# A change to a kernel

A Trainium2 kernel in raw Bass. Each change is traced through the code before it is run; then its result is given, and at the end why.

## The inputs

From the reference program:

~~~python
kernel_name = 'mk_flamingo_gated_d1_seqx_r4_d9bd2f'
~~~

The reference program's inputs, by name, type and shape:

~~~text
x: float32 [4, 1024, 256]
ctx_768: float32 [4, 154, 192]
g_xattn: float32 [1]
g_ffn: float32 [1]
L0_xattn_Wq: float32 [256, 1024]
L0_xattn_Wk: float32 [192, 1024]
L0_xattn_Wv: float32 [192, 1024]
L0_xattn_Wo: float32 [1024, 256]
L0_xattn_bo: float32 [256]
L0_ffn_up: float32 [8, 512, 256]
L0_ffn_gate: float32 [8, 512, 256]
L0_ffn_down: float32 [8, 256, 512]
L0_ffn_router: float32 [8, 256]
L0_ffn_w_up_s: float32 [512, 256]
L0_ffn_w_gate_s: float32 [512, 256]
L0_ffn_w_down_s: float32 [256, 512]
~~~

## The kernel

This version passes the check below. Parts that the changes do not touch are left out, as marked.

~~~python
from contextlib import ExitStack
import concourse.bass as bass
from concourse import mybir
P = 128
ALU = mybir.AluOpType
ACT = mybir.ActivationFunctionType
F32 = mybir.dt.float32
F32R = mybir.dt.float32r
I32 = mybir.dt.int32
BF16 = mybir.dt.bfloat16
AX_X = mybir.AxisListType.X
# ... lines 12 to 17 stand in the diff
    INNER = Wq.shape[1]
    PAIRS = INNER // P
    DH = P // 2
    SCALE = float(DH) ** -0.5
    NC = D // P
    KP = DC // 2
    PK = 2 * KEYS
    NB = B * Nq // BLK
    KA = (PK - P) // 2
    CH = [(0, KA), (KA, P), (KA + P, KA)]
    MID = KEYS - KA
    assert MID == DH and PAIRS == 8 and NC == 2 and Nq == 2 * BLK
    with ExitStack() as ctx:
        def sb(name, shape, dt=F32):
            return ctx.enter_context(nc.sbuf_tensor(name, shape, dt))
        def sem(name):
            return ctx.enter_context(nc.semaphore(name))
        wq = [sb(f"wq_{s}", [P, NC, INNER], F32R) for s in ("hi", "lo")]
        wk = [sb(f"wk_{s}", [KP, 2, INNER], F32R) for s in ("hi", "lo")]
        wv = [sb(f"wv_{s}", [KP, 2, INNER], F32R) for s in ("hi", "lo")]
        wo = [sb(f"wo_{s}", [P, PAIRS, D], F32R) for s in ("hi", "lo")]
        cx = [sb(f"cx_{s}", [KP, 2, KEYS + P], F32R) for s in ("hi", "lo")]
        cx_raw = sb("cx_raw", [KP, 2, KEYS + P])
        kst = [sb(f"kst_{s}", [P, PAIRS, PK], F32R) for s in ("hi", "lo")]
        VW = 3 * DH + P
        vst = [sb(f"vst_{s}", [P, PAIRS, VW], F32R) for s in ("hi", "lo")]
        qT = [sb(f"qT_{s}", [P, 4, BLK], F32R) for s in ("hi", "lo")]
        prob = sb("prob", [P, 3, TILES, PK])
        pT = [sb(f"pT_{s}", [P, 3, BLK], F32R) for s in ("hi", "lo")]
        oT = [sb(f"oT_{s}", [P, PAIRS, BLK], F32R) for s in ("hi", "lo")]
        xw = sb("xw", [P, 3, TILES, D])
# ... lines 49 to 51 left out
        tbo = sb("tbo", [P, D])
        gate = sb("gate", [P, 1])
        tg = sb("tg", [P, 1])
        nmax = sb("nmax", [P, 3, TILES, 2])
        den = sb("den", [P, 3, TILES, 2])
        rden = sb("rden", [P, 3, TILES, 2])
        st = [sb(f"st{i}", [P, TILES, 6]) for i in range(2)]
        mv = [sb(f"mv{i}", [P, TILES, 2]) for i in range(2)]
# ... lines 60 to 70 stand in the diff
        cx_in = sem("cx_in"); cx_hi = sem("cx_hi"); cx_lo = sem("cx_lo")
        kv_done = sem("kv_done"); kv_hi = sem("kv_hi"); kv_lo = sem("kv_lo")
        x_in = sem("x_in"); ln1 = sem("ln1"); xn_done = sem("xn_done"); xb_done = sem("xb_done")
        xt_done = sem("xt_done"); xt_hi = sem("xt_hi"); xt_lo = sem("xt_lo")
        q_done = sem("q_done"); q_hi = sem("q_hi"); q_lo = sem("q_lo")
        s_done = sem("s_done"); max_done = sem("max_done"); exp_done = sem("exp_done")
        rden_done = sem("rden_done"); p_done = sem("p_done")
        t_done = sem("t_done"); pt_hi = sem("pt_hi"); pt_lo = sem("pt_lo")
        pv_done = sem("pv_done"); o_hi = sem("o_hi"); o_lo = sem("o_lo")
        wo_done = sem("wo_done"); x1_done = sem("x1_done"); ln2 = sem("ln2"); xn2_done = sem("xn2_done")
        x1_out = sem("x1_out"); xn2_out = sem("xn2_out")
        chain = sem("chain"); pool_go = sem("pool_go"); dve_go = sem("dve_go")
        xb = x.rearrange("b (k t p) c -> (b k) p t c", t=TILES, p=P)
        x1b = x1_dram.rearrange("(n t p) c -> n p t c", t=TILES, p=P)
        xn2b = xn2_dram.rearrange("(n t p) c -> n p t c", t=TILES, p=P)
        cxb = ctxT.rearrange("b (k p) s -> b p k s", p=KP)
        block = ctx.enter_context(nc.Block())
# ... lines 88 to 112 stand in the diff
                    sp.dma_start(xw[:, 1 - k], xb[n + 1]).then_inc(x_in, 16)
                sp.wait_ge(x1_done, 4 * n + 8)
                sp.dma_start(x1b[n], xw[:, k]).then_inc(x1_out, 16)
                sp.wait_ge(xn2_done, n + 2)
                sp.dma_start(xn2b[n], xn).then_inc(xn2_out, 16)
            sp.sem_inc(x1_out, 1)
            with sp.Fori(0, B - 1) as b:
                block_io(2 * b, 0, True)
                load_ctx(b + 1)
                block_io(2 * b + 1, 1, True)
            block_io(NB - 2, 0, True)
            block_io(NB - 1, 1, False)
            sp.wait_ge(x1_out, 16 * NB + 1)
            sp.wait_ge(xn2_out, 16 * NB + 1)
        @block.gpsimd
        def _(pool):
            pool.memset(ident[:, :], 0.0).then_inc(ident0, 1)
            pool.wait_ge(ident0, 1)
            pool.affine_select(out=ident[:, :], in_=ident[:, :], compare_op=ALU.not_equal, fill=1.0,
                               base=0, pattern=[[-1, P]], channel_multiplier=1).then_inc(ident_done, 1)
            for s in range(2):
                pool.memset(kst[s][:, :, :].bitcast(F32), 0.0).then_inc(zeroed, 1)
                pool.memset(vst[s][:, :, :].bitcast(F32), 0.0).then_inc(zeroed, 1)
            pool.wait_ge(tbo_done, 1)
            def apply_ln1(n, k, stored):
                pool.wait_ge(ln1, n + 1)
                if stored:
                    pool.wait_ge(xn2_out, 16 * stored[0] + 1)
                pool.sem_inc(pool_go, 1)
                for t in range(TILES):
                    pool.tensor_scalar(xn[:, t, :], xw[:, k, t, :], sc[0][:, 3, t:t + 1], sc[0][:, 4, t:t + 1],
                                       ALU.mult, ALU.add).then_inc(xn_done, 1)
                pool.wait_ge(xn_done, 4 * n + 5)
                pool.tensor_tensor(xw[:, k], xw[:, k], tbo[:, :].unsqueeze(1).broadcast_to([P, TILES, D]),
                                   ALU.add).then_inc(xb_done, 1)
            def apply_ln2(n, k, last):
# ... lines 149 to 152 left out
                for t in range(TILES):
                    i = pool.tensor_scalar(xn[:, t, :], xw[:, k, t, :], sc[1][:, 3, t:t + 1], sc[1][:, 4, t:t + 1],
                                           ALU.mult, ALU.add)
                i.then_inc(xn2_done, 1)
            def normalise(n, p):
                pool.wait_ge(rden_done, 8 * n + p + 1)
                pool.tensor_tensor(prob[:, p % 3].rearrange("p t (h k) -> p (t h) k", h=2),
                                   prob[:, p % 3].rearrange("p t (h k) -> p (t h) k", h=2),
                                   rden[:, p % 3].rearrange("p t h -> p (t h)").unsqueeze(2)
                                   .broadcast_to([P, 2 * TILES, KEYS]), ALU.mult).then_inc(p_done, 1)
# ... lines 163 to 175 stand in the diff
                blk(2 * b + 1, 1, False)
            blk(NB - 2, 0, False)
            blk(NB - 1, 1, True)
# ... lines 179 to 189 stand in the diff
            def q_high(n, p):
                act.wait_ge(q_done, 8 * n + p + 1)
                act.copy(qT[0][:, p % 4, :], ps[:, BQ, :]).then_inc(q_hi, 1)
# ... lines 193 to 199 stand in the diff
                                       accum_out=den[:, p % 3, t, h:h + 1])
                i.then_inc(exp_done, 1)
            def pt_high(n, p, c):
                act.wait_ge(t_done, 3 * (8 * n + p) + c + 5)
                act.copy(pT[0][0:CH[c][1], c, :], ps[0:CH[c][1], BT + (3 * p + c) % 2, :]).then_inc(pt_hi, 1)
# ... lines 205 to 262 stand in the diff
            blk(NB - 2, B - 1, 0, False)
            blk(NB - 1, B - 1, 1, True)
        @block.vector
        def _(dve):
            def low(out, src, hi, done):
# ... lines 268 to 278 stand in the diff
            def rstd(which, base, done):
                v, m, s = mv[which][:, :, 1], mv[which][:, :, 0], sc[which]
                dve.wait_ge(chain, base)
                dve.tensor_scalar(s[:, 0, :], v, EPS, None, ALU.add).then_inc(chain, 1)
                dve.wait_ge(chain, base + 1)
                dve.tensor_scalar(s[:, 1, :].bitcast(I32), s[:, 0, :].bitcast(I32), -0.5, float(0x5f3759df),
                                  ALU.mult, ALU.add).then_inc(chain, 1)
                for i in range(NEWTON):
                    out = s[:, 1 if i < NEWTON - 1 else 3, :]
                    dve.wait_ge(chain, base + 3 * i + 2)
                    dve.tensor_tensor(s[:, 2, :], s[:, 1, :], s[:, 1, :], ALU.mult).then_inc(chain, 1)
                    dve.wait_ge(chain, base + 3 * i + 3)
                    dve.scalar_tensor_tensor(s[:, 2, :], s[:, 2, :], -0.5, s[:, 0, :], ALU.mult, ALU.mult)\
                       .then_inc(chain, 1)
                    dve.wait_ge(chain, base + 3 * i + 4)
# ... lines 294 to 311 stand in the diff
            def xt_low(n, c):
                dve.wait_ge(xt_hi, 2 * n + c + 1)
                low(xT[1][:, c, :], ps[:, BQ, :], xT[0][:, c, :], xt_lo)
            def maxima(n, p, t):
                dve.wait_ge(s_done, 4 * (8 * n + p) + t + 1)
                dve.tensor_reduce(nmax[:, p % 3, t, :], ps[:, t, 0:PK].rearrange("p (h k) -> p h k", h=2),
                                  AX_X, ALU.max, negate=True).then_inc(max_done, 1)
            def recip(n, p):
                dve.wait_ge(exp_done, 4 * (8 * n + p) + 8)
                dve.reciprocal(rden[:, p % 3], den[:, p % 3]).then_inc(rden_done, 1)
            def pt_low(n, p, c):
                dve.wait_ge(pt_hi, 3 * (8 * n + p) + c + 1)
                r = slice(0, CH[c][1])
                low(pT[1][r, c, :], ps[r, BT + (3 * p + c) % 2, :], pT[0][r, c, :], pt_lo)
# ... lines 326 to 409 stand in the diff
            blk(NB - 2, B - 1, 0, False)
            blk(NB - 1, B - 1, 1, True)
        @block.tensor
        def _(pe):
            def mm3(out, parts, first, last):
                n = 3 * len(parts)
                i = 0
                for a, b in parts:
                    for u, v in ((a[0], b[0]), (a[0], b[1]), (a[1], b[0])):
                        r = pe.matmul(out, u, v, start=first and i == 0, stop=last and i == n - 1)
                        i += 1
                return r
            def cut(pair, *key):
                return [w[key] for w in pair]
# ... lines 424 to 545 stand in the diff
            blk(NB - 2, B - 1, 0, False)
            blk(NB - 1, B - 1, 1, True)
def feed_forward(nc, comb, x1_dram, g_ffn, gateT, upT, downT, routerT, gate_sT, up_sT, down_sT, out):
    T, D2 = comb.shape
    D = D2 // 2
    E, _, H = gateT.shape
    NC, HC = D // P, H // P
    NT = T // P
    NB = T // BLK
# ... lines 555 to 559 left out
    with ExitStack() as outer:
        W = outer.enter_context(nc.sbuf_tensor("W", [P, E * EW], F32))
        Wv = W[:, :].rearrange("p (e w) -> p e w", e=E)
        ident = outer.enter_context(nc.sbuf_tensor("ident2", [P, P], F32))
        tg = outer.enter_context(nc.sbuf_tensor("tg2", [P, 1], F32))
# ... lines 565 to 569 left out
def shared_and_route(nc, comb, x1_dram, g_ffn, gateT, upT, downT, routerT, gate_sT, up_sT, down_sT,
                     Wv, ident, tg, slot_token, tile_expert, OOB):
    T, D = comb.shape[0], comb.shape[1] // 2
    E, _, H = gateT.shape
    NC, HC, NT, NB = D // P, H // P, T // P, T // BLK
    SC = slot_token.shape[1]
    with ExitStack() as ctx:
        def sb(name, shape, dt=F32):
            return ctx.enter_context(nc.sbuf_tensor(name, shape, dt))
        def sem(name):
            return ctx.enter_context(nc.semaphore(name))
# ... lines 581 to 594 left out
        stage = Wv[:, E - 1, :]
        rT = sb("rT", [P, NC, E])
        rTs = [sb(f"rT_{s}", [P, NC, E], F32R) for s in ("hi", "lo")]
        gate = sb("gate2", [P, 1])
        before = sb("before", [P, P], BF16)
# ... lines 600 to 614 left out
        first = sb("first", [P, E])
# ... lines 616 to 620 left out
        ps = ctx.enter_context(nc.psum_tensor("ps2", [P, 8, 512], F32))
# ... lines 622 to 736 left out
            def blk(n, k, last):
                silu(n, 2)
                high(n, 2)
                if not last:
                    x_high(n + 1, 1 - k)
                silu(n, 3)
                high(n, 3)
                if not last:
                    for j in range(2):
                        silu(n + 1, j)
                        high(n + 1, j)
# ... lines 748 to 843 left out
            def blk(i, k, last):
                n = 2 * i + k
                gated(n, 2)
                if not last:
                    x_low(n + 1, 1 - k)
                gated(n, 3)
                if not last:
                    gated(n + 1, 0)
                add_base(n, i, k)
                if not last:
                    gated(n + 1, 1)
# ... lines 855 to 861 left out
            def mm3(out, parts, first, last):
                n = 3 * len(parts)
                i = 0
                for a, b in parts:
                    for u, v in ((a[0], b[0]), (a[0], b[1]), (a[1], b[0])):
                        r = pe.matmul(out, u, v, start=first and i == 0, stop=last and i == n - 1)
                        i += 1
                return r
            def transposes(i, k):
                pe.wait_ge(xl_in[k], 16 * i + 16)
                for c in range(NC):
                    for t in range(TILES):
                        r = pe.transpose(ps[:, 2 * k + c, t * P:(t + 1) * P], xl[:, k, t, c * P:(c + 1) * P],
                                         ident[:, :])
                    r.then_inc(xt_ps, 1)
# ... lines 877 to 947 left out
    D = comb.shape[1] // 2
    NC, HC = D // P, H // P
# ... lines 950 to 954 left out
        def sem(name):
            return ctx.enter_context(nc.semaphore(name))
# ... lines 957 to 964 left out
        ps = ctx.enter_context(nc.psum_tensor("ps3", [P, 8, 512], F32))
# ... lines 966 to 1015 left out
            def step(j, r):
                gather(j, r + 2)
                scatter(j, r - 1)
# ... lines 1019 to 1033 left out
            def step(j, r):
                silu(j, r)
                rows_out(j, r + 1)
# ... lines 1037 to 1059 left out
            def transposes(j, r):
                i = j * LOOP + r
                pe.wait_ge(rows_in[r % RING], 16 * (j * (LOOP // RING) + r // RING + 1))
                if r >= 1:
                    pe.wait_ge(xt_sb, i)
                for c in range(NC):
                    k = pe.transpose(ps[:, XB, c * P:(c + 1) * P], rows[r % RING][:, c * P:(c + 1) * P], ident[:, :])
                k.then_inc(xt_ps, 1)
# ... lines 1068 to 1143 left out
~~~

## The check

Each version is built for the chip and then run in the instruction-level simulator with its race detector on. The run must end, and the outputs must be finite and agree with the reference within bounds. A version can fail by a data race, a semaphore race, a deadlock, NaN or inf, wrong values, a read of memory that it has not written, or a refusal by the build. The simulator fills memory that was never written with NaN and refuses most reads of bytes that still belong to an earlier tile. The race detector takes semaphore waits and drains, with what follows from them, as order. Queue order serves between TensorE's matmuls and transposes, except in the row-tile case below; on another engine it does not order a compute instruction's write after an earlier compute instruction's read, whatever the distance. It also counts as data races, when nothing orders them, two engines on one PSUM bank and 32-partition quadrant, reads included; two matmuls from different row tiles of one tiling mode into one bank and quadrant; and two Pool instructions in which different Q7 cores both read or both write the same 16 partitions, the cores being counted from each operand's start partition. A wait on an engine's compute instruction covers its earlier compute instructions. Most reads of SBUF or PSUM bytes last written under another tensor's name are refused, padding included.

## Change 1, to the kernel above

~~~diff
--- before.py
+++ after.py
@@ -12,6 +12,8 @@
 EPS = 1e-5
 TILES = 4
 BLK = TILES * P
+def first(n):
+    return isinstance(n, int) and n == 0
 def attention(nc, x, ctxT, g_xattn, Wq, Wk, Wv, Wo, bo, x1_dram, xn2_dram):
     B, Nq, D = x.shape
     DC, KEYS = ctxT.shape[1:]
@@ -60,11 +62,16 @@
         sc = [sb(f"sc{i}", [P, 5, TILES]) for i in range(2)]
         ps = ctx.enter_context(nc.psum_tensor("ps", [P, 8, 512], F32))
         BT, BQ, BV = 4, 6, 7
-        V_PARTS = [(slice(0, KA), slice(0, DH), BQ), (slice(0, DH), slice(3 * DH, 4 * DH), BV),
-                   (slice(DH, P), slice(4 * DH, 5 * DH), BT), (slice(0, KA), slice(2 * DH, 3 * DH), BT + 1)]
-        stage = [prob[:, :].rearrange("p a t k -> p (a t k)")[:, 0:2048],
-                 xw[:, 1:3].rearrange("p a t c -> p (a t c)")]
-        w_in = [sem(f"w{i}_in") for i in range(4)]
+        V_PARTS = [(slice(0, KA), slice(0, DH)), (slice(0, DH), slice(3 * DH, 4 * DH)),
+                   (slice(DH, P), slice(4 * DH, 5 * DH)), (slice(0, KA), slice(2 * DH, 3 * DH))]
+        stage0 = prob[:, :].rearrange("p a t k -> p (a t k)")[:, 0:NC * INNER]
+        stage1 = xw[:, 1:3].rearrange("p a t c -> p (a t c)")
+        half = xw[:, 1].rearrange("p t c -> p (t c)")
+        WEIGHTS = [(Wk, wk, KP, 2, stage0), (Wv, wv, KP, 2, stage1), (Wq, wq, P, NC, stage0)]
+        for i in range(2):
+            m = PAIRS // 2
+            WEIGHTS.append((Wo[i * m * P:(i + 1) * m * P, :], [w[:, i * m:(i + 1) * m] for w in wo], P, m, half))
+        w_in = [sem(f"w{i}_in") for i in range(5)]
         ident0 = sem("ident0"); ident_done = sem("ident_done"); zeroed = sem("zeroed")
         w_hi = sem("w_hi"); w_lo = sem("w_lo")
         gate_in = sem("gate_in"); tg_done = sem("tg_done"); tbo_done = sem("tbo_done")
@@ -88,25 +95,25 @@
         @block.sync
         def _(sp):
             def load_ctx(b):
-                sp.wait_ge(cx_lo, b)
+                sp.wait_ge(cx_lo, b + 1)
                 sp.dma_start(cx_raw[:, :, 0:KEYS], cxb[b]).then_inc(cx_in, 16)
                 sp.dma_start(cx_raw[:, :, KEYS:KEYS + MID], cxb[b, :, :, KA:KEYS]).then_inc(cx_in, 16)
                 sp.dma_start(cx_raw[:, :, KEYS + MID:KEYS + P], cxb[b, :, :, 0:MID]).then_inc(cx_in, 16)
-            cx_first = cxb[0]
-            for i, (w, p) in enumerate(((Wk, KP), (Wv, KP))):
-                sp.dma_start(stage[i][0:p].rearrange("p (k n) -> p k n", k=2),
+            def load_weight(i):
+                w, _, p, m, stage = WEIGHTS[i]
+                sp.dma_start(stage[0:p].rearrange("p (k n) -> p k n", k=m),
                              w.rearrange("(k p) n -> p k n", p=p)).then_inc(w_in[i], 16)
+            sp.sem_inc(cx_lo, 1)
+            load_weight(0)
+            load_ctx(0)
+            sp.dma_start(xw[:, 0], xb[0]).then_inc(x_in, 16)
             sp.dma_start(gate[:, :], g_xattn.rearrange("(a b) -> a b", a=1).broadcast_to([P, 1])).then_inc(gate_in, 16)
             sp.dma_start(tbo[:, :], bo.rearrange("(a b) -> a b", a=1).broadcast_to([P, D])).then_inc(gate_in, 16)
-            sp.dma_start(cx_raw[:, :, 0:KEYS], cx_first).then_inc(cx_in, 16)
-            sp.dma_start(cx_raw[:, :, KEYS:KEYS + MID], cx_first[:, :, KA:KEYS]).then_inc(cx_in, 16)
-            sp.dma_start(cx_raw[:, :, KEYS + MID:KEYS + P], cx_first[:, :, 0:MID]).then_inc(cx_in, 16)
-            sp.dma_start(xw[:, 0], xb[0]).then_inc(x_in, 16)
-            for i, (w, m) in ((2, (Wq, NC)), (3, (Wo, PAIRS))):
-                sp.wait_ge(w_lo, i - 1)
-                sp.dma_start(stage[i % 2].rearrange("p (k n) -> p k n", k=m),
-                             w.rearrange("(k p) n -> p k n", p=P)).then_inc(w_in[i], 16)
-            sp.wait_ge(w_lo, 4)
+            load_weight(1)
+            for i, before in ((2, 1), (3, 2), (4, 4)):
+                sp.wait_ge(w_lo, before)
+                load_weight(i)
+            sp.wait_ge(w_lo, 5)
             def block_io(n, k, more):
                 if more:
                     sp.wait_ge(x1_out, 16 * n + 1)
@@ -163,13 +170,18 @@
             pool.sem_inc(xn2_out, 1)
             pool.sem_inc(xn_done, 1)
             pool.sem_inc(xn2_done, 1)
-            pool.wait_ge(w_lo, 4)
+            pool.wait_ge(w_lo, 2)
             apply_ln1(0, 0, None)
+            normalise(0, 0)
+            normalise(0, 1)
             def blk(n, k, last):
-                for p in range(PAIRS):
+                for p in range(2, PAIRS):
                     normalise(n, p)
-                    if p == 6 and not last:
+                    if p == 4 and not last:
                         apply_ln1(n + 1, 1 - k, [n])
+                if not last:
+                    normalise(n + 1, 0)
+                    normalise(n + 1, 1)
                 apply_ln2(n, k, last)
             with pool.Fori(0, B - 1) as b:
                 blk(2 * b, 0, False)
@@ -179,11 +191,10 @@
         @block.scalar
         def _(act):
             act.sem_inc(exp_done, 4)
-            act.wait_ge(gate_in, 32)
-            act.activation(tg[:, :], gate[:, :], ACT.Tanh).then_inc(tg_done, 1)
-            for i, (w, p) in enumerate(((wk, KP), (wv, KP), (wq, P), (wo, P))):
+            def weight_high(i):
+                _, w, p, m, stage = WEIGHTS[i]
                 act.wait_ge(w_in[i], 16)
-                act.copy(w[0][:, :, :].rearrange("p k n -> p (k n)"), stage[i % 2][0:p]).then_inc(w_hi, 1)
+                act.copy(w[0][:, :, :].rearrange("p k n -> p (k n)"), stage[0:p]).then_inc(w_hi, 1)
             def xt_high(n, c):
                 act.wait_ge(xt_done, 2 * n + c + 1)
                 act.copy(xT[0][:, c, :], ps[:, BQ, :]).then_inc(xt_hi, 1)
@@ -193,7 +204,7 @@
             def exps(n, p, t):
                 act.wait_ge(max_done, 4 * (8 * n + p) + t + 1)
                 if t == 0:
-                    act.wait_ge(t_done, 3 * (8 * n + max(p - 2, 0)) + 4)
+                    act.wait_ge(t_done, 3 * (8 * n + max(p - 2, 0)) + (1 if p == 0 else 4))
                 for h in range(2):
                     i = act.activation(prob[:, p % 3, t, h * KEYS:(h + 1) * KEYS], ps[:, t, h * KEYS:(h + 1) * KEYS],
                                        ACT.Exp, bias=nmax[:, p % 3, t, h:h + 1],
@@ -205,58 +216,93 @@
             def o_high(n, p):
                 act.wait_ge(pv_done, 8 * n + p + 1)
                 act.copy(oT[0][:, p, :], ps[:, BV, :]).then_inc(o_hi, 1)
-            def kv_high(b):
+            def cx_high(b):
                 act.wait_ge(kv_done, 8 * b + 1)
                 act.wait_ge(cx_in, 48 * b + 48)
                 act.copy(cx[0][:, :, :], cx_raw[:, :, :]).then_inc(cx_hi, 1)
-                for j in range(4):
-                    act.wait_ge(kv_done, 8 * b + j + 2)
-                    for h in range(2):
-                        r = slice(h * DH, (h + 1) * DH)
-                        i = act.activation(kst[0][r, 2 * j:2 * j + 2, h * KEYS:(h + 1) * KEYS],
-                                           ps[r, BT + j % 2, 0:PK].rearrange("p (a k) -> p a k", a=2),
-                                           ACT.Copy, scale=SCALE)
-                    i.then_inc(kv_hi, 1)
-                for j, (r, c, bank) in enumerate(V_PARTS):
-                    act.wait_ge(kv_done, 8 * b + j + 6)
-                    act.copy(vst[0][r, :, c], ps[r, bank, :].rearrange("p (a d) -> p a d", d=DH)).then_inc(kv_hi, 1)
+            def k_high(b, j):
+                act.wait_ge(kv_done, 8 * b + j + 2)
+                for h in range(2):
+                    r = slice(h * DH, (h + 1) * DH)
+                    i = act.activation(kst[0][r, 2 * j:2 * j + 2, h * KEYS:(h + 1) * KEYS],
+                                       ps[r, j, 0:PK].rearrange("p (a k) -> p a k", a=2), ACT.Copy, scale=SCALE)
+                i.then_inc(kv_hi, 1)
+            def v_high(b, j):
+                r, c = V_PARTS[j]
+                act.wait_ge(kv_done, 8 * b + j + 6)
+                act.copy(vst[0][r, :, c], ps[r, BT + j, :].rearrange("p (a d) -> p a d", d=DH)).then_inc(kv_hi, 1)
+            def step(n, b, k, p, last):
+                change = k == 1 and not last
+                ahead = (n, p + 2) if p < 6 else (n + 1, 0) if p == 7 and not last else None
+                if p < 7:
+                    exps(n, p + 1, 3)
+                pt_high(n, p, 0)
+                if p == 5 and not last:
+                    xt_high(n + 1, 1)
+                if ahead:
+                    exps(*ahead, 0)
+                if p == 6 and change:
+                    k_high(b + 1, 0)
+                pt_high(n, p, 1)
+                if p >= 1:
+                    o_high(n, p - 1)
+                if ahead:
+                    exps(*ahead, 1)
+                if p == 6 and change:
+                    k_high(b + 1, 1)
+                if p < 4:
+                    q_high(n, p + 4)
+                if p > 4 and not last:
+                    q_high(n + 1, p - 5)
+                pt_high(n, p, 2)
+                if ahead:
+                    exps(*ahead, 2)
+                if p == 4 and not last:
+                    xt_high(n + 1, 0)
+                if p == 4 and change:
+                    cx_high(b + 1)
+                if p == 6 and change:
+                    k_high(b + 1, 2)
+                    k_high(b + 1, 3)
+            def blk(n, b, k, last):
+                for p in range(1, PAIRS):
+                    step(n, b, k, p, last)
+                if last:
+                    o_high(n, 7)
+                    return
+                exps(n + 1, 0, 3)
+                o_high(n, 7)
+                exps(n + 1, 1, 0)
+                q_high(n + 1, 3)
+                exps(n + 1, 1, 1)
+                exps(n + 1, 1, 2)
+                if k == 1:
+                    for j in range(4):
+                        v_high(b + 1, j)
+                step(n + 1, b + k, 1 - k, 0, False)
+            weight_high(0)
+            cx_high(0)
+            act.wait_ge(gate_in, 32)
+            act.activation(tg[:, :], gate[:, :], ACT.Tanh).then_inc(tg_done, 1)
+            weight_high(1)
             act.wait_ge(zeroed, 4)
-            act.wait_ge(tg_done, 1)
-            for c in range(NC):
-                xt_high(0, c)
-            for p in range(2):
+            for j in range(4):
+                k_high(0, j)
+            weight_high(2)
+            xt_high(0, 0)
+            v_high(0, 0)
+            xt_high(0, 1)
+            v_high(0, 1)
+            for p in range(4):
                 q_high(0, p)
-            def blk(n, b, k, last):
-                if k == 0:
-                    kv_high(b)
-                exps(n, 0, 0)
-                exps(n, 0, 1)
-                q_high(n, 2)
-                exps(n, 0, 2)
-                exps(n, 0, 3)
-                q_high(n, 3)
-                for t in range(TILES):
-                    exps(n, 1, t)
-                for p in range(PAIRS):
-                    ex = p + 2 < PAIRS
-                    pt_high(n, p, 0)
-                    if ex:
-                        exps(n, p + 2, 0)
-                    pt_high(n, p, 1)
-                    if ex:
-                        exps(n, p + 2, 1)
-                        exps(n, p + 2, 2)
-                    pt_high(n, p, 2)
-                    if ex:
-                        exps(n, p + 2, 3)
-                    if p + 4 < PAIRS:
-                        q_high(n, p + 4)
-                    if p >= 6 and not last:
-                        xt_high(n + 1, p - 6)
-                    o_high(n, p)
-                if not last:
-                    for p in range(2):
-                        q_high(n + 1, p)
+                exps(0, p // 2, 2 * (p % 2))
+                if p < 3:
+                    exps(0, p // 2, 2 * (p % 2) + 1)
+            v_high(0, 2)
+            v_high(0, 3)
+            weight_high(3)
+            weight_high(4)
+            step(0, 0, 0, 0, False)
             with act.Fori(0, B - 1) as b:
                 blk(2 * b, b, 0, False)
                 blk(2 * b + 1, b, 1, False)
@@ -268,11 +314,11 @@
                 dve.tensor_tensor(out, src, hi.bitcast(F32), ALU.subtract).then_inc(done, 1)
             dve.sem_inc(x1_done, 4)
             dve.sem_inc(o_lo, 1)
-            dve.wait_ge(tg_done, 1)
-            dve.tensor_scalar(tbo[:, :], tbo[:, :], tg[:, 0:1], None, ALU.mult).then_inc(tbo_done, 1)
-            for i, (w, p) in enumerate(((wk, KP), (wv, KP), (wq, P), (wo, P))):
+            dve.sem_inc(pt_lo, 2)
+            def weight_low(i):
+                _, w, p, m, stage = WEIGHTS[i]
                 dve.wait_ge(w_hi, i + 1)
-                low(w[1][:, :, :].rearrange("p k n -> p (k n)"), stage[i % 2][0:p],
+                low(w[1][:, :, :].rearrange("p k n -> p (k n)"), stage[0:p],
                     w[0][:, :, :].rearrange("p k n -> p (k n)"), w_lo)
             NEWTON = 3
             STAT = 4 + 3 * NEWTON
@@ -294,18 +340,34 @@
                     dve.scalar_tensor_tensor(out, s[:, 2, :], 1.5, s[:, 1, :], ALU.add, ALU.mult).then_inc(chain, 1)
                 dve.wait_ge(chain, base + 3 * NEWTON + 2)
                 dve.scalar_tensor_tensor(s[:, 4, :], m, -1.0, s[:, 3, :], ALU.mult, ALU.mult).then_inc(done, 1)
-            def stats1(n, k):
-                dve.wait_ge(x_in, 16 * n + 16)
-                dve.wait_ge(xn_done, 4 * n + 1)
-                for t in range(TILES):
-                    i = dve.bn_stats(st[0][:, t, :], xw[:, k, t, :])
-                i.then_inc(chain, 1)
+            def x_stats(n, k, t):
+                if t == 0:
+                    dve.wait_ge(x_in, 16 * n + 16)
+                    dve.wait_ge(xn_done, 4 * n + 1)
+                i = dve.bn_stats(st[0][:, t, :], xw[:, k, t, :])
+                if t == TILES - 1:
+                    i.then_inc(chain, 1)
+            def x_scales(n):
                 dve.wait_ge(chain, 2 * STAT * n + 1)
                 dve.sem_inc(dve_go, 1)
                 for t in range(TILES):
                     i = dve.bn_aggr(mv[0][:, t, :], st[0][:, t, :])
                 i.then_inc(chain, 1)
                 rstd(0, 2 * STAT * n + 2, ln1)
+            def x1_stats(n, k, t):
+                if t == 0:
+                    dve.wait_ge(xn2_done, n + 1)
+                    dve.wait_ge(x1_done, 4 * n + 8)
+                i = dve.bn_stats(st[1][:, t, :], xw[:, k, t, :])
+                if t == TILES - 1:
+                    i.then_inc(chain, 1)
+            def x1_scales(n):
+                dve.wait_ge(chain, 2 * STAT * n + 3 * STAT + 1)
+                dve.sem_inc(dve_go, 1)
+                for t in range(TILES):
+                    i = dve.bn_aggr(mv[1][:, t, :], st[1][:, t, :])
+                i.then_inc(chain, 1)
+                rstd(1, 2 * STAT * n + 3 * STAT + 2, ln2)
             def q_low(n, p):
                 dve.wait_ge(q_hi, 8 * n + p + 1)
                 low(qT[1][:, p % 4, :], ps[:, BQ, :], qT[0][:, p % 4, :], q_lo)
@@ -326,84 +388,128 @@
             def o_low(n, p):
                 dve.wait_ge(o_hi, 8 * n + p + 1)
                 low(oT[1][:, p, :], ps[:, BV, :], oT[0][:, p, :], o_lo)
-            def kv_low(b):
+            def cx_low(b):
                 dve.wait_ge(cx_hi, b + 1)
                 low(cx[1][:, :, :], cx_raw[:, :, :], cx[0][:, :, :], cx_lo)
-                for j in range(4):
-                    dve.wait_ge(kv_hi, 8 * b + j + 1)
-                    for h in range(2):
-                        r = slice(h * DH, (h + 1) * DH)
-                        part = kst[0][r, 2 * j:2 * j + 2, h * KEYS:(h + 1) * KEYS]
-                        i = dve.scalar_tensor_tensor(kst[1][r, 2 * j:2 * j + 2, h * KEYS:(h + 1) * KEYS],
-                                                     ps[r, BT + j % 2, 0:PK].rearrange("p (a k) -> p a k", a=2),
-                                                     SCALE, part.bitcast(F32), ALU.mult, ALU.subtract)
-                    i.then_inc(kv_lo, 1)
-                for j, (r, c, bank) in enumerate(V_PARTS):
-                    dve.wait_ge(kv_hi, 8 * b + j + 5)
-                    low(vst[1][r, :, c], ps[r, bank, :].rearrange("p (a d) -> p a d", d=DH), vst[0][r, :, c], kv_lo)
-            def residual(n, k):
-                dve.wait_ge(xb_done, n + 1)
-                for t in range(TILES):
-                    dve.wait_ge(wo_done, 4 * n + t + 1)
-                    dve.scalar_tensor_tensor(xw[:, k, t, :], ps[:, t, 0:D], tg[:, 0:1], xw[:, k, t, :],
-                                             ALU.mult, ALU.add).then_inc(x1_done, 1)
-                dve.wait_ge(xn2_done, n + 1)
-                dve.wait_ge(x1_done, 4 * n + 8)
-                for t in range(TILES):
-                    i = dve.bn_stats(st[1][:, t, :], xw[:, k, t, :])
-                i.then_inc(chain, 1)
-                dve.wait_ge(chain, 2 * STAT * n + 3 * STAT + 1)
-                dve.sem_inc(dve_go, 1)
-                for t in range(TILES):
-                    i = dve.bn_aggr(mv[1][:, t, :], st[1][:, t, :])
-                i.then_inc(chain, 1)
-                rstd(1, 2 * STAT * n + 3 * STAT + 2, ln2)
-            stats1(0, 0)
+            def k_low(b, j):
+                dve.wait_ge(kv_hi, 8 * b + j + 1)
+                for h in range(2):
+                    r = slice(h * DH, (h + 1) * DH)
+                    part = kst[0][r, 2 * j:2 * j + 2, h * KEYS:(h + 1) * KEYS]
+                    i = dve.scalar_tensor_tensor(kst[1][r, 2 * j:2 * j + 2, h * KEYS:(h + 1) * KEYS],
+                                                 ps[r, j, 0:PK].rearrange("p (a k) -> p a k", a=2),
+                                                 SCALE, part.bitcast(F32), ALU.mult, ALU.subtract)
+                i.then_inc(kv_lo, 1)
+            def v_low(b, j):
+                r, c = V_PARTS[j]
+                dve.wait_ge(kv_hi, 8 * b + j + 5)
+                low(vst[1][r, :, c], ps[r, BT + j, :].rearrange("p (a d) -> p a d", d=DH), vst[0][r, :, c], kv_lo)
+            def residual(n, k, t):
+                if t == 0:
+                    dve.wait_ge(xb_done, n + 1)
+                dve.wait_ge(wo_done, 4 * n + t + 1)
+                dve.scalar_tensor_tensor(xw[:, k, t, :], ps[:, BT + t, 0:D], tg[:, 0:1], xw[:, k, t, :],
+                                         ALU.mult, ALU.add).then_inc(x1_done, 1)
+            def step(n, b, k, p, last):
+                change = k == 1 and not last
+                ahead = (n, p + 2) if p < 6 else (n + 1, 0) if p == 7 and not last else None
+                def between(t):
+                    if p == 0 and not first(n):
+                        x1_stats(n - 1, 1 - k, t)
+                    if p == 3 and not last:
+                        x_stats(n + 1, 1 - k, t)
+                if ahead:
+                    maxima(*ahead, 0)
+                pt_low(n, p, 0)
+                if p == 5 and not last:
+                    xt_low(n + 1, 1)
+                if p < 7:
+                    recip(n, p + 1)
+                between(0)
+                if p == 6 and change:
+                    k_low(b + 1, 0)
+                if ahead:
+                    maxima(*ahead, 1)
+                pt_low(n, p, 1)
+                between(1)
+                if p >= 1:
+                    o_low(n, p - 1)
+                if ahead:
+                    maxima(*ahead, 2)
+                if p == 6 and change:
+                    k_low(b + 1, 1)
+                if p < 4:
+                    q_low(n, p + 4)
+                if p > 4 and not last:
+                    q_low(n + 1, p - 5)
+                between(2)
+                pt_low(n, p, 2)
+                if ahead:
+                    maxima(*ahead, 3)
+                between(3)
+                if p == 4 and not last:
+                    xt_low(n + 1, 0)
+                if p == 4 and change:
+                    cx_low(b + 1)
+                if p == 6 and change:
+                    k_low(b + 1, 2)
+                    k_low(b + 1, 3)
+                if p == 0 and not first(n):
+                    x1_scales(n - 1)
+                if p == 3 and not last:
+                    x_scales(n + 1)
+            def blk(n, b, k, last):
+                for p in range(1, PAIRS):
+                    step(n, b, k, p, last)
+                if last:
+                    o_low(n, 7)
+                    for t in range(TILES):
+                        residual(n, k, t)
+                    dve.sem_inc(chain, STAT)
+                    for t in range(TILES):
+                        x1_stats(n, k, t)
+                    x1_scales(n)
+                    return
+                maxima(n + 1, 1, 0)
+                recip(n + 1, 0)
+                o_low(n, 7)
+                residual(n, k, 0)
+                q_low(n + 1, 3)
+                for t in range(1, TILES):
+                    maxima(n + 1, 1, t)
+                    residual(n, k, t)
+                if k == 1:
+                    for j in range(4):
+                        v_low(b + 1, j)
+                step(n + 1, b + k, 1 - k, 0, False)
+            weight_low(0)
+            cx_low(0)
+            for t in range(TILES):
+                x_stats(0, 0, t)
+            x_scales(0)
             dve.sem_inc(chain, STAT)
+            dve.wait_ge(tg_done, 1)
+            dve.tensor_scalar(tbo[:, :], tbo[:, :], tg[:, 0:1], None, ALU.mult).then_inc(tbo_done, 1)
+            weight_low(1)
             dve.wait_ge(zeroed, 4)
-            for c in range(NC):
-                xt_low(0, c)
-            for p in range(2):
+            for j in range(4):
+                k_low(0, j)
+            weight_low(2)
+            xt_low(0, 0)
+            v_low(0, 0)
+            xt_low(0, 1)
+            v_low(0, 1)
+            for p in range(4):
                 q_low(0, p)
-            def blk(n, b, k, last):
-                if k == 0:
-                    kv_low(b)
-                for t in range(TILES):
-                    maxima(n, 0, t)
-                q_low(n, 2)
-                recip(n, 0)
-                q_low(n, 3)
-                for t in range(TILES):
-                    maxima(n, 1, t)
-                recip(n, 1)
-                for p in range(PAIRS):
-                    ex = p + 2 < PAIRS
-                    if ex:
-                        maxima(n, p + 2, 0)
-                    pt_low(n, p, 0)
-                    if ex:
-                        maxima(n, p + 2, 1)
-                    pt_low(n, p, 1)
-                    if ex:
-                        maxima(n, p + 2, 2)
-                    pt_low(n, p, 2)
-                    if ex:
-                        maxima(n, p + 2, 3)
-                    if p + 4 < PAIRS:
-                        q_low(n, p + 4)
-                    if ex:
-                        recip(n, p + 2)
-                    if p == 5 and not last:
-                        stats1(n + 1, 1 - k)
-                    if p >= 6 and not last:
-                        xt_low(n + 1, p - 6)
-                    o_low(n, p)
-                if not last:
-                    for p in range(2):
-                        q_low(n + 1, p)
-                else:
-                    dve.sem_inc(chain, STAT)
-                residual(n, k)
+                if p == 2:
+                    recip(0, 0)
+                maxima(0, p // 2, 2 * (p % 2))
+                maxima(0, p // 2, 2 * (p % 2) + 1)
+            v_low(0, 2)
+            v_low(0, 3)
+            weight_low(3)
+            weight_low(4)
+            step(0, 0, 0, 0, False)
             with dve.Fori(0, B - 1) as b:
                 blk(2 * b, b, 0, False)
                 blk(2 * b + 1, b, 1, False)
@@ -424,122 +530,166 @@
             ALLP = slice(None)
             def transposes(n, c):
                 if c == 0:
+                    if not first(n):
+                        pe.wait_ge(q_lo, 8 * n)
                     pe.wait_ge(xn_done, 4 * n + 5)
                 else:
                     pe.wait_ge(xt_lo, 2 * n + 1)
                 for t in range(TILES):
                     i = pe.transpose(ps[:, BQ, t * P:(t + 1) * P], xn[:, t, c * P:(c + 1) * P], ident[:, :])
                 i.then_inc(xt_done, 1)
-            def project_q(n, p):
+            def project_q(n, b, k, p):
+                if p == 0:
+                    pe.wait_ge(xt_lo, 2 * n + 2)
+                elif p == 4:
+                    pe.wait_ge(x1_done, 4 * n + 3)
+                    if k == 0:
+                        pe.wait_ge(kv_lo, 8 * b + 7)
+                else:
+                    pe.wait_ge(q_lo, 8 * n + p)
                 mm3(ps[:, BQ, :], [(cut(wq, ALLP, c, slice(p * P, (p + 1) * P)), cut(xT, ALLP, c, ALLP))
                                    for c in range(NC)], True, True).then_inc(q_done, 1)
-            def scores(n, p, t):
+            def scores(n, b, k, p, t):
+                if t == 0:
+                    pe.wait_ge(q_lo, 8 * n + p + 1)
+                if p == 0 and k == 0:
+                    pe.wait_ge(kv_lo, 8 * b + t + 1)
                 pe.wait_ge(exp_done, 4 * (8 * n + p) + t + 1)
                 mm3(ps[:, t, 0:PK], [(cut(qT, ALLP, p % 4, slice(t * P, (t + 1) * P)), cut(kst, ALLP, p, ALLP))],
                     True, True).then_inc(s_done, 1)
-            def transpose_p(n, p, c):
+            def transpose_p(n, b, k, p, c):
                 c0, m = CH[c]
+                if c == 0:
+                    pe.wait_ge(p_done, 8 * n + p + 1)
+                if p == 0 and c < 2:
+                    pe.wait_ge(x1_done, 4 * n + c + 1)
+                    if k == 0:
+                        pe.wait_ge(kv_lo, 8 * b + c + 5)
+                pe.wait_ge(pt_lo, 3 * (8 * n + p) + c + 1)
                 for t in range(TILES):
                     i = pe.transpose(ps[0:m, BT + (3 * p + c) % 2, t * P:(t + 1) * P],
                                      prob[:, p % 3, t, c0:c0 + m], ident[:, :])
                 i.then_inc(t_done, 1)
-            def values(n, p, c):
+            def values(n, b, k, p, c):
                 m = CH[c][1]
-                pe.wait_ge(pt_lo, 3 * (8 * n + p) + c + 1)
+                if c == 0:
+                    pe.wait_ge(o_lo, 8 * n + p + 1)
+                if p == 0 and c == 0:
+                    pe.wait_ge(x1_done, 4 * n + 4)
+                    if k == 0:
+                        pe.wait_ge(kv_lo, 8 * b + 8)
+                pe.wait_ge(pt_lo, 3 * (8 * n + p) + c + 3)
                 cols = (slice(0, P), slice(3 * DH, 3 * DH + P), slice(DH, DH + P))[c]
                 i = mm3(ps[:, BV, :], [(cut(vst, slice(0, m), p, cols), cut(pT, slice(0, m), c, ALLP))],
                         c == 0, c == 2)
                 if c == 2:
                     i.then_inc(pv_done, 1)
             def out_proj(n, t, last):
+                if t == 2 and not last:
+                    pe.wait_ge(q_lo, 8 * n + 12)
                 for p in range(PAIRS):
                     if t == 0 and p >= PAIRS - 2:
                         pe.wait_ge(o_lo, 8 * n + p + 2)
-                    i = mm3(ps[:, t, 0:D], [(cut(oT, ALLP, p, slice(t * P, (t + 1) * P)), cut(wo, ALLP, p, ALLP))],
+                    i = mm3(ps[:, BT + t, 0:D], [(cut(oT, ALLP, p, slice(t * P, (t + 1) * P)), cut(wo, ALLP, p, ALLP))],
                             p == 0, p == PAIRS - 1)
                 i.then_inc(wo_done, 1)
-            def project_kv(n, b):
-                pe.wait_ge(cx_lo, b + 1)
-                for j in range(4):
-                    if j >= 2:
-                        pe.wait_ge(kv_lo, 8 * b + j - 1)
-                    for a in range(2):
-                        p = 2 * j + a
-                        i = mm3(ps[:, BT + j % 2, a * KEYS:(a + 1) * KEYS],
-                                [(cut(wk, ALLP, c, slice(p * P, (p + 1) * P)), cut(cx, ALLP, c, slice(0, KEYS)))
-                                 for c in range(2)], True, True)
-                    i.then_inc(kv_done, 1)
-                keys = (slice(0, KA), slice(KEYS, KEYS + P), slice(KEYS, KEYS + P), slice(MID, KEYS))
-                for j, (s, odd) in enumerate(zip(keys, (0, 0, 1, 1))):
-                    m = s.stop - s.start
-                    if j >= 2:
-                        pe.wait_ge(kv_lo, 8 * b + j + 1)
-                    rhs = [[w[:, c, :].rearrange("p (a two d) -> p two a d", two=2, d=DH)[:, odd] for w in wv]
-                           for c in range(2)]
-                    mm3(ps[0:m, V_PARTS[j][2], :].rearrange("p (a d) -> p a d", d=DH),
-                        [(cut(cx, ALLP, c, s), rhs[c]) for c in range(2)], True, True).then_inc(kv_done, 1)
+            def project_k(b, j, n):
+                if n is not None:
+                    pe.wait_ge(exp_done, 4 * (8 * n + PAIRS) + j + 1)
+                if j == 0:
+                    pe.wait_ge(cx_lo, b + 2)
+                for a in range(2):
+                    p = 2 * j + a
+                    i = mm3(ps[:, j, a * KEYS:(a + 1) * KEYS],
+                            [(cut(wk, ALLP, c, slice(p * P, (p + 1) * P)), cut(cx, ALLP, c, slice(0, KEYS)))
+                             for c in range(2)], True, True)
+                i.then_inc(kv_done, 1)
+            def project_v(b, j, n):
+                if n is not None:
+                    pe.wait_ge(x1_done, 4 * n + j + 5)
+                s = (slice(0, KA), slice(KEYS, KEYS + P), slice(KEYS, KEYS + P), slice(MID, KEYS))[j]
+                m, odd = s.stop - s.start, j // 2
+                rhs = [[w[:, c, :].rearrange("p (a two d) -> p two a d", two=2, d=DH)[:, odd] for w in wv]
+                       for c in range(2)]
+                mm3(ps[0:m, BT + j, :].rearrange("p (a d) -> p a d", d=DH),
+                    [(cut(cx, ALLP, c, s), rhs[c]) for c in range(2)], True, True).then_inc(kv_done, 1)
+            def step(n, b, k, p, last):
+                change = k == 1 and not last
+                here, nxt = (n, b, k), (n + 1, b + k, 1 - k)
+                ahead = (*here, p + 2) if p < 6 else (*nxt, 0) if p == 7 and not last else None
+                if ahead:
+                    scores(*ahead, 0)
+                if p == 6 and change:
+                    project_k(b + 1, 0, n)
+                transpose_p(*here, p, 0)
+                if p == 5 and not last:
+                    transposes(n + 1, 1)
+                if p >= 1:
+                    values(*here, p - 1, 1)
+                if ahead:
+                    scores(*ahead, 1)
+                if p == 6 and change:
+                    project_k(b + 1, 1, n)
+                transpose_p(*here, p, 1)
+                if p >= 1:
+                    values(*here, p - 1, 2)
+                if ahead:
+                    scores(*ahead, 2)
+                if p == 6 and change:
+                    project_k(b + 1, 2, n)
+                if p < 4:
+                    project_q(*here, p + 4)
+                if p > 4 and not last:
+                    project_q(*nxt, p - 5)
+                transpose_p(*here, p, 2)
+                if ahead:
+                    scores(*ahead, 3)
+                if p == 6 and change:
+                    project_k(b + 1, 3, n)
+                if p == 4 and not last:
+                    transposes(n + 1, 0)
+                values(*here, p, 0)
+            def blk(n, b, k, last):
+                nxt = (n + 1, b + k, 1 - k)
+                for p in range(1, PAIRS):
+                    step(n, b, k, p, last)
+                values(n, b, k, 7, 1)
+                if not last:
+                    scores(*nxt, 1, 0)
+                values(n, b, k, 7, 2)
+                out_proj(n, 0, last)
+                if not last:
+                    project_q(*nxt, 3)
+                for t in range(1, TILES):
+                    if not last:
+                        scores(*nxt, 1, t)
+                    out_proj(n, t, last)
+                if last:
+                    return
+                if k == 1:
+                    for j in range(4):
+                        project_v(b + 1, j, n)
+                step(*nxt, 0, False)
             pe.sem_inc(kv_done, 1)
             pe.sem_inc(t_done, 4)
+            pe.wait_ge(w_lo, 1)
+            for j in range(4):
+                project_k(0, j, None)
             pe.wait_ge(ident_done, 1)
             transposes(0, 0)
+            pe.wait_ge(w_lo, 2)
+            project_v(0, 0, None)
             transposes(0, 1)
-            pe.wait_ge(w_lo, 4)
-            pe.wait_ge(xt_lo, 2)
-            project_q(0, 0)
-            pe.wait_ge(q_lo, 1)
-            project_q(0, 1)
-            def blk(n, b, k, last):
-                if k == 0:
-                    pe.wait_ge(q_lo, 8 * n + 2)
-                    project_kv(n, b)
-                    pe.wait_ge(kv_lo, 8 * b + 4)
-                else:
-                    pe.wait_ge(q_lo, 8 * n + 2)
-                for t in range(TILES):
-                    pe.wait_ge(x1_done, 4 * n + t + 1)
-                    scores(n, 0, t)
-                if k == 0:
-                    pe.wait_ge(kv_lo, 8 * b + 8)
-                project_q(n, 2)
-                pe.wait_ge(q_lo, 8 * n + 3)
-                project_q(n, 3)
-                for t in range(TILES):
-                    scores(n, 1, t)
-                for p in range(PAIRS):
-                    ex = p + 2 < PAIRS
-                    if ex:
-                        pe.wait_ge(q_lo, 8 * n + p + 3)
-                        scores(n, p + 2, 0)
-                    pe.wait_ge(p_done, 8 * n + p + 1)
-                    transpose_p(n, p, 0)
-                    if ex:
-                        scores(n, p + 2, 1)
-                    transpose_p(n, p, 1)
-                    if ex:
-                        scores(n, p + 2, 2)
-                    pe.wait_ge(o_lo, 8 * n + p + 1)
-                    values(n, p, 0)
-                    transpose_p(n, p, 2)
-                    if ex:
-                        scores(n, p + 2, 3)
-                    values(n, p, 1)
-                    if p + 4 < PAIRS:
-                        pe.wait_ge(q_lo, 8 * n + p + 4)
-                        project_q(n, p + 4)
-                    if p >= 6 and not last:
-                        if p == 6:
-                            pe.wait_ge(q_lo, 8 * n + 8)
-                        transposes(n + 1, p - 6)
-                    values(n, p, 2)
-                if not last:
-                    pe.wait_ge(xt_lo, 2 * n + 4)
-                    project_q(n + 1, 0)
-                out_proj(n, 0, last)
-                if not last:
-                    pe.wait_ge(q_lo, 8 * n + 9)
-                    project_q(n + 1, 1)
-                for t in range(1, TILES):
-                    out_proj(n, t, last)
+            project_v(0, 1, None)
+            pe.wait_ge(w_lo, 3)
+            for p in range(4):
+                project_q(0, 0, 0, p)
+                scores(0, 0, 0, p // 2, 2 * (p % 2))
+                scores(0, 0, 0, p // 2, 2 * (p % 2) + 1)
+            pe.wait_ge(q_lo, 4)
+            project_v(0, 2, None)
+            project_v(0, 3, None)
+            step(0, 0, 0, 0, False)
             with pe.Fori(0, B - 1) as b:
                 blk(2 * b, b, 0, False)
                 blk(2 * b + 1, b, 1, False)
~~~

### Trace

**1. The diff, hunk by hunk.**
- Module level: a helper `first(n)`, true only for the Python integer 0.
- Allocation: `V_PARTS` loses its bank field; `stage0` is `prob`, `stage1` is `xw[:, 1:3]`, `half` is `xw[:, 1]`; Wo is split in two; `w_in` goes from four to five semaphores.
- SP: `load_ctx` waits `cx_lo >= b + 1`, with `sp.sem_inc(cx_lo, 1)` added; loads are reordered and the last `w_lo` wait is 5.
- Pool: `w_lo` wait 4 becomes 2; `normalise(0, 0)` and `(0, 1)` move to the prologue; `blk` is rotated by two pairs.
- ACT: tanh moves behind `weight_high(0)` and `cx_high(0)`; K evacuates from banks 0-3, V from banks 4-7; `exps` for p == 0 waits `t_done` plus 1.
- DVE: the tanh gate product on `tbo` moves behind `weight_low(0)`, `cx_low(0)`, `x_stats` and `x_scales`; `pt_lo` gets an initial 2; the stages are rotated.
- PE: waits move into the helpers, `out_proj` uses banks 4-7, K banks 0-3, V banks 4-7.

**2. Weight staging: are the shapes right and the stages free?** NC == 2, PAIRS == 8, so INNER is 1024 and D is 256. `stage0[0:NC * INNER]` is 2048 columns, as before. `half` holds 4*256 = 1024 columns, and a Wo half is m*D = 4*256 = 1024, so the sizes match. Wq goes over `prob` after `w_lo >= 1`, when `weight_low(0)` has read Wk. The first Wo half goes into `xw[:, 1]` after `w_lo >= 2`, when Wv has been read; the second after `w_lo >= 4`, when `weight_low(3)` has read the first. `block_io(0, 0, True)` loads `xb[1]` into `xw[:, 1]` only after `w_lo >= 5`. These reuses are ordered by full semaphore counts.

**3. `cx_lo` with its offset.** SP increments once, then `load_ctx(0)` waits for 1, which its own increment meets. The DVE increment cannot come earlier: `cx_low(0)` waits `cx_hi >= 1`, ACT's copy waits `cx_in >= 48`, and those DMAs stand behind SP's wait. PE's `project_k(0, 0, None)` waits `cx_lo >= 2`, so it needs `cx_low(0)`. For b = 1 the load waits 2, hence the previous low part was made. The offset is consistent.

**4. ACT prologue, run by hand.** `weight_high(0)` waits `w0_in >= 16`, which SP's first DMA gives. `cx_high(0)` waits `kv_done >= 1`, given by PE's `sem_inc(kv_done, 1)`, and `cx_in >= 48`. Then `gate_in >= 32` comes from two DMAs issued after `load_ctx(0)` and the x load, none waiting on anything later. The tanh therefore runs and `tg_done` reaches 1. `weight_high(1)` waits `w1_in`, also issued without a further wait. `zeroed >= 4` comes from the four Pool memsets. ACT does not stall up to there.

**5. DVE prologue, run by hand.** Its stream begins with three `sem_inc`s (`x1_done`, `o_lo`, `pt_lo`). Then:
- `weight_low(0)` waits `w_hi >= 1`: met.
- `cx_low(0)` waits `cx_hi >= 1`: met.
- `x_stats(0, 0, 0)` executes `dve.wait_ge(x_in, 16 * n + 16)`: 16, met by the load of `xb[0]`.
- Next is `dve.wait_ge(xn_done, 4 * n + 1)`: with n = 0 this asks for 1.

Who gives that 1? The only initial increment is Pool's `pool.sem_inc(xn_done, 1)`. The other increments are the `tensor_scalar`s of `apply_ln1`, which stand after it in Pool's stream.

**6. Pool prologue, run by hand.** Pool's order is memset of `ident`, `wait_ge(ident0, 1)`, `affine_select`, four memsets, then the unchanged line `pool.wait_ge(tbo_done, 1)`. After that come only function definitions, which emit nothing, and then `pool.sem_inc(xn2_out, 1)` and `pool.sem_inc(xn_done, 1)`. So the `xn_done` increment stands behind the wait for `tbo_done`.

Who increments `tbo_done`? Only DVE: `dve.tensor_scalar(tbo[:, :], tbo[:, :], tg[:, 0:1], None, ALU.mult).then_inc(tbo_done, 1)`. The diff moved that line below `x_stats(0, 0, t)`, `x_scales(0)` and `dve.sem_inc(chain, STAT)`. Before the change it stood right after `dve.sem_inc(o_lo, 1)`, ahead of the call `stats1(0, 0)`, so Pool was released first.

**7. Is the cycle real?** DVE stands at `xn_done >= 1` in `x_stats(0, 0, 0)`. Pool stands at `tbo_done >= 1`. Pool's increment of `xn_done` is later in Pool's own queue than its wait, and DVE's product on `tbo` is later in DVE's own queue than its wait. Each engine takes its stream in order: the Trainium skill (PSUM page) calls the VectorE and GpSimd queues strict FIFO, and a `sem_inc` written behind a `wait_ge` in one block is not taken first.

Could another increment rescue it? The hunk offsets show whether the Pool wait moved: the SP hunk ends with offset +7 (`-88,25 +95,25`) and the next begins at `-163 +170`, again +7. Nothing between has changed, and `pool.wait_ge(tbo_done, 1)` stays. Lines 149-152 are left out, but they lie inside `apply_ln2`, which is emitted only after the Pool prologue. Lines 49-51 lie between buffer allocations, before any engine block. SP, ACT and PE show no increment of `xn_done` or `tbo_done`. The cycle is closed on the first pass, whatever the timing.

**8. How far do the others get, and does anything fail sooner?** PE waits `w_lo >= 1`, and `project_k(0, 0..3)` writes banks 0-3, then `transposes(0, 0)` waits `xn_done >= 5` and stops. ACT evacuates K from bank j after `kv_done >= j + 2`. PE then touches none of those banks, and DVE's `k_low` is never reached, so no two engines share a bank unordered. `kst[0]` is written after `zeroed >= 4`, behind the memsets. ACT goes on to `weight_high(2)` and stops at `xt_high(0, 0)`. SP stops at `w_lo >= 2`, which `weight_low(1)` would give. No race stands among what has run.

**9. Remaining places, briefly.**
- `first` as a tensor name in the routing stage and as a parameter of `mm3` is local and does not disturb the module function; in a `Fori`, `n` is no Python int, so the test is false there.
- `transpose_p(0, .., 0, 0)` waits `pt_lo >= 1`, given by the initial 2, and chunk 2 waits 3, which is `pt_low(0, 0, 0)`. Two banks alternate, so the offset fits.
- `exps` at p == 0, block n, waits `t_done >= 24n + 1`. The initial 4 stands for one more than the count, so this is met after the third transpose of pair 5 of block n-1 at 24n - 2; pair 5's last has count 24(n-1) + 18 + 4 = 24n - 2. The slot 0 of `prob` was last pair 6's, whose last transpose gives 24n + 1. That agrees.

**10. Weighing.** The DVE-Pool cycle over `xn_done` and `tbo_done` is met in the prologue, on every schedule, before any block of the loop. The rotated stages are never reached. Nothing found in the instructions that precede it is a race, an uninitialised read or an illegal operand. The forecast is a run that stops with DVE at `x_stats(0, 0, 0)` and Pool at its `tbo_done` wait: a deadlock.

Verdict before the run: it deadlocks (chance of passing: 3 in 100).

### Result

The version deadlocked.

~~~text
DeadlockException: Deadlock detected!
simulate(): machine quiescent with 49 timeline(s) still parked — deadlock:
  core 0 I-1627: parked on SemWait { wait: SyncWait { sync_type: semaphore, id: 121, ant_name: Some("xn_done"), wait_mode: sem_ge_imm, wait_value: Some(1), wait_reg: None }, receive_overhead_ns: 7 }
  core 0 I-173: parked on SemWait { wait: SyncWait { sync_type: semaphore, id: 112, ant_name: Some("tbo_done"), wait_mode: sem_ge_imm, wait_value: Some(1), wait_reg: None }, receive_overhead_ns: 8 }
  core 0 I-3279: parked on SemWait { wait: SyncWait { sync_type: semaphore, id: 121, ant_name: Some("xn_done"), wait_mode: sem_ge_imm, wait_value: Some(5), wait_reg: None }, receive_overhead_ns: 29 }
[cut]
~~~

## Trying a fix

Steps 5 to 7 found this. I-1627, parked on `xn_done` at 1, is DVE's `x_stats(0, 0, 0)`; I-173, on `tbo_done` at 1, is Pool; I-3279, on `xn_done` at 5, is PE's `transposes(0, 0)`. The rest is cut. Pool must increment `xn_done` before waiting for `tbo`.

~~~diff
--- before.py
+++ after.py
@@ -141,5 +141,4 @@
                 pool.memset(kst[s][:, :, :].bitcast(F32), 0.0).then_inc(zeroed, 1)
                 pool.memset(vst[s][:, :, :].bitcast(F32), 0.0).then_inc(zeroed, 1)
-            pool.wait_ge(tbo_done, 1)
             def apply_ln1(n, k, stored):
                 pool.wait_ge(ln1, n + 1)
@@ -171,4 +170,5 @@
             pool.sem_inc(xn_done, 1)
             pool.sem_inc(xn2_done, 1)
+            pool.wait_ge(tbo_done, 1)
             pool.wait_ge(w_lo, 2)
             apply_ln1(0, 0, None)
~~~

Pool now gives the initial `xn_done` before it waits, so DVE can pass `x_stats` and `x_scales` and make `tbo`; `apply_ln1(0, 0, None)` still reads `tbo` only after `tbo_done`. No total changes. The risk is a second fault in the rotated stages, which never ran: their printed counts for banks 4 to 7, `pt_lo`, `chain` and `kv_lo` agree when recounted, but lines 149 to 152 are unseen. A pass is likely. Chance of passing: 86 in 100.

The patched version passed the check.

The run confirms that ending the cycle was enough for the check; the patched version was not run on a chip. The patch cures the fault and gives up none of the change: DVE makes `tbo` before `weight_low(1)`, so `w_lo >= 2` already implies the moved wait. "Pool must increment `xn_done` before waiting for `tbo`" is too strong: making `tbo` ahead of `x_stats(0, 0, t)` would also break the cycle, by the code.

## Why change 1 failed

The deciding rule is from the code: each wait precedes, in its own engine's program, the increment that the other needs. The Trainium skill's hang page lists unsatisfiable semaphore waits as a cause of hangs. A chip would hang too (not run).

In the kernel before the change the same Pool lines were harmless: DVE's product stood ahead of `stats1(0, 0)` and waited only for `tg_done`.

The trace in hindsight. The forecast was right, by the true cause. Steps 5 and 6 decided it.

Step 9 is false where it says of `24n + 1` "this is met after the third transpose of pair 5": that gives 4 + 24(n-1) + 18 = 24n - 2, three short. Pair 6's last transpose meets it, as the same bullet then says. "The initial 4 stands for one more than the count" is wrong as well: it adds four to the number of transposes.

Step 6's "right after" `dve.sem_inc(o_lo, 1)` skips `dve.wait_ge(tg_done, 1)`, which stood between; the argument is unharmed.

Step 9's remark on `n` inside `Fori` rests on a guess about the builder. The deadlocked run says nothing of the rotated stages, which it never reached; the patched version, which keeps them unaltered, passed the check.

To carry over. When an instruction that increments a semaphore is moved later on its engine, list the waits it now stands behind and, on the engine that waits for it, every increment that sits behind that wait, the initial `sem_inc`s included. If one of the listed waits can be met only by one of those increments, directly or through further engines, the run deadlocks.
